# A change to a kernel

A Trainium2 kernel in raw Bass. Each change is traced through the code before it is run; then its result is given, and at the end why.

## The inputs

From the reference program:

~~~python
kernel_name = 'mk_audio_tower_d1_tok_audfeat1024_r4_bc4ad7'
~~~

The reference program's inputs, by name, type and shape:

~~~text
x: float32 [16, 750, 256]
L0_tok_h0: float32 [8]
L0_attn_qkv_weight: float32 [768, 256]
L0_attn_proj_weight: float32 [256, 256]
L0_attn_proj_bias: float32 [256]
L0_ffn_gate_w: float32 [8, 256]
L0_ffn_expert_w: float32 [8, 256, 256]
~~~

## The kernel

This version passes the check below. Parts that the changes do not touch are left out, as marked.

~~~python
from contextlib import ExitStack
import concourse.bass as bass
from concourse import mybir
F32 = mybir.dt.float32
F32R = mybir.dt.float32r
BF16 = mybir.dt.bfloat16
I32 = mybir.dt.int32
U32 = mybir.dt.uint32
ALU = mybir.AluOpType
ACT = mybir.ActivationFunctionType
AX_X = mybir.AxisListType.X
P = 128
C = 256
KC = C // P
TAPS = 8
GRP = 32
HD = 8
E = 8
# ... lines 19 to 24 stand in the diff
ROW = C + 3
RING = 8
WLEAD = RING - 1
# ... lines 28 to 34 stand in the diff
def audio_tower(nc, x, h0, wqkvT, wprojT, bias, gateT, wexpT, const_c, tap_c, out):
    B, N, _ = x.shape
    NL1 = (N + TAPS - 1) // 2
    NT = (NL1 + TAPS - 1) // 2
    NJ = NT // GRP
    NP = B // 2
    TT = 2 * NT // P
# ... lines 42 to 47 left out
    RANK = 448
    NG = C // GRP
    HPG = P // HD
    assert NT % GRP == 0 and (2 * NT) % P == 0 and TT == 3 and FIRST == 4 * GRP - LEAD
    assert FIRST + P * (NJ - 1) == N and NT == 3 * 64
    xp = x.rearrange("(s b) n c -> s n b c", b=2)
    out_rows = out.rearrange("b t c -> (b t) c")
    NTOK = B * NT
    assert NTOK == 3072
    sorted_rows = nc.dram_tensor("sorted_rows", (E * REGION, ROW), F32, kind="Internal").ap()
    with ExitStack() as ctx:
        def sb(name, shape, dt=F32):
            return ctx.enter_context(nc.sbuf_tensor(name, shape, dt))
        def sem(name):
            return ctx.enter_context(nc.semaphore(name))
        def two(name, shape, dt=F32):
            return [sb(f"{name}{i}", shape, dt) for i in range(2)]
        gate = sb("gate", [P, KC, E])
        wqkv_hi, wqkv_lo = sb("wqkv_hi", [P, KC, 3 * C], F32R), sb("wqkv_lo", [P, KC, 3 * C], F32R)
        wproj_hi, wproj_lo = sb("wproj_hi", [P, KC, C], F32R), sb("wproj_lo", [P, KC, C], F32R)
        wexp_hi, wexp_lo = sb("wexp_hi", [P, KC, E * C], F32R), sb("wexp_lo", [P, KC, E * C], F32R)
        bias_bc = sb("bias_bc", [P, C])
        consts = sb("consts", [P, NCONST])
        def const(name):
            return consts[:, CONSTS[name][0]:CONSTS[name][1]]
        ident = const("ident")
        mask = const("mask")
        taps = sb("taps", [MID, SPAN + GRP])
        h0_bc = sb("h0_bc", [MID, TAPS])
        stage = sb("stage", [P, E * C])
        tap_terms = stage[0:MID, 0:TAPS * (SPAN + GRP)].rearrange("p (k x) -> p k x", k=TAPS)
        wexp = stage[:, :]
        levels = sb("levels", [MID, 2 * P])
        second = sb("second", [MID, GRP])
        filt = sb("filt", [P, 3, GRP])
        eps_t = sb("eps_t", [P, 1])
        zero_row = sb("zero_row", [P, ROW])
        before = sb("before", [P, P], BF16)
        ones = sb("ones", [P, P], BF16)
        warm_rows = sb("warm_rows", [P, 512], BF16)
# ... lines 88 to 107 left out
        wproj = att[1][:, 0:KC, :]
        smax = two("smax", [P, TT])
        key = two("key", [P, TT * E])
        kmax = two("kmax", [P, TT])
        onehot = two("onehot", [P, TT * E], BF16)
        seen = two("seen", [P, E], BF16)
        seen_part = two("seen_part", [P, E], BF16)
# ... lines 115 to 128 stand in the diff
        y = [xb[1][:, i, :] for i in range(RING)]
        token = [sb(f"token{i}", [P, 1], U32) for i in range(RING)]
        sxn = [xn1[i % 2][:, i // 2, :] for i in range(4)]
        sT_hi = [xT_hi[i % 2][:, :, P * (i // 2):P * (i // 2 + 1)] for i in range(4)]
        sT_lo = [xT_lo[i % 2][:, :, P * (i // 2):P * (i // 2 + 1)] for i in range(4)]
# ... lines 134 to 139 stand in the diff
        x_loaded = [sem("x_loaded0"), sem("x_loaded1")]
        scattered = [sem("scattered0"), sem("scattered1")]
        srow_loaded = [sem(f"srow_loaded{i}") for i in range(RING)]
        y_stored = [sem(f"y_stored{i}") for i in range(RING)]
        names = """taps_loaded const_loaded wqkv_loaded wproj_loaded wexp_loaded margin_stored zero_ready id_start
            kv_ones levels_zero warm_rows_zero filt_terms filt_levels filt_ps filt_ready wqkv_hi_ready wqkv_split wproj_hi_ready wproj_split wexp_plus wexp_hi_ready wexp_split rank_consts
            conv_done h_ready hb_ready stats1_done var1_ready std1_ready rstd1_ready shift1_ready xn1_ready
# ... lines 147 to 150 left out
            seen_parts seen_ready rank_done place_ready pos_summed pos_ready id_ready total_done plan_step rows_planned plan_ready
            sxn_ready st_done sT_hi_ready sT_lo_ready expert_done y_ready""".split()
        S = {n: sem(n) for n in names}
        block = ctx.enter_context(nc.Block())
        def run_steps(eng, step):
            step(-1, 1, 1, now=False, prev=False, old=False)
            step(0, 0, 1, prev=False, old=False)
            step(1, 1, 2, old=False)
            step(2, 0, 2)
            with eng.Fori(1, NP // 2 - 1) as i:
                step(i * 2 + 1, 1, i + 2)
                step(i * 2 + 2, 0, i + 2)
            step(NP - 1, 1, NP // 2 + 1, nxt=False)
            step(NP, 0, NP // 2 + 1, nxt=False, now=False)
            step(NP + 1, 1, NP // 2 + 2, nxt=False, now=False, prev=False)
        def run_tiles(eng, tile):
            for j in range(-3, RING):
                tile(j, j % RING, j // RING)
            with eng.Fori(1, (TILES - 3) // RING) as i:
                for u in range(RING):
                    tile(i * RING + u, u, i)
            for j in range((TILES - 3) // RING * RING, TILES):
                tile(j, j % RING, j // RING)
        fetched = [0]
        def fetch(eng, n, offsets, max_val):
            fetched[0] += 1
            regs = [eng.alloc_register(f"offset{fetched[0]}_{i}") for i in range(n)]
            eng.load(regs, offsets)
# ... lines 179 to 184 stand in the diff
            sp.dma_start(h0_bc[:, :], h0.rearrange("(a k) -> a k", a=1).to_broadcast([MID, TAPS])).then_inc(S["taps_loaded"], 16)
            def load(s, a):
                xs = xp[s]
                sp.dma_start(xb[a][:, 0:Q:NJ, :], xs[0:P, :, :]).then_inc(x_loaded[a], 16)
                for b in range(2):
                    sp.dma_start(xb[a][:, NJ * b + 1:NJ * (b + 1), :],
                                 xs[FIRST:N, b, :].rearrange("(j p) c -> p j c", p=P)).then_inc(x_loaded[a], 16)
            load(0, 0)
            for k in range(KC):
                sp.dma_start(wqkv[k], wqkvT[k * P:(k + 1) * P, :]).then_inc(S["wqkv_loaded"], 16)
            load(1, 1)
            sp.dma_start(consts[:, :], const_c).then_inc(S["const_loaded"], 16)
            sp.dma_start(bias_bc[:, :], bias.rearrange("(a k) -> a k", a=1).to_broadcast([P, C])).then_inc(S["const_loaded"], 16)
            sp.dma_start(wproj, wprojT.rearrange("(k p) o -> p k o", p=P)).then_inc(S["wproj_loaded"], 16)
            sp.dma_start(gate[:, :, :], gateT.rearrange("(k p) o -> p k o", p=P)).then_inc(S["wproj_loaded"], 16)
            sp.wait_ge(S["filt_levels"], 1)
            sp.dma_start(wexp, wexpT[0:P, :]).then_inc(S["wexp_loaded"], 16)
            sp.wait_ge(S["zero_ready"], 1)
            margins = sorted_rows.rearrange("(e r) c -> r e c", r=REGION)[0:P, :, :]
            sp.dma_start(margins, zero_row[:, :].rearrange("p (a c) -> p a c", a=1).to_broadcast([P, E, ROW])).then_inc(S["margin_stored"], 16)
            def step(s, a):
                sp.wait_ge(S["conv_done"], s + 2)
                load(s + 3, 1 - a)
            step(-1, 1)
            step(0, 0)
            sp.wait_ge(S["wexp_split"], 1)
            sp.dma_start(wexp, wexpT[P:, :]).then_inc(S["wexp_loaded"], 16)
# ... lines 212 to 231 stand in the diff
        def _(pool):
            nc.gpsimd.memset(levels[:, :], 0.0).then_inc(S["levels_zero"], 1)
            nc.gpsimd.memset(warm_rows[:, :], 0.0).then_inc(S["warm_rows_zero"], 1)
            nc.gpsimd.memset(w_off[:, :], 0)
            nc.gpsimd.memset(r_off[:, :], 0)
            nc.gpsimd.memset(zero_row[:, :], 0.0).then_inc(S["zero_ready"], 1)
            for a in range(2):
# ... lines 239 to 242 left out
            nc.gpsimd.memset(ones[:, :], 1.0)
            pool.wait_ge(S["const_loaded"], 32)
            nc.gpsimd.tensor_copy(before[:, :], const("before"))
            nc.gpsimd.tensor_copy(seen[0][:, :], const("start")).then_inc(S["rank_consts"], 1)
            for a in range(2):
                nc.gpsimd.tensor_copy(row[a][:, :, TOKEN], const("ids")[:, TT * a:TT * a + TT]).then_inc(S["id_start"], 1)
            pool.wait_ge(S["id_start"], 2)
            pool.wait_ge(S["rank_consts"], 1)
            def step(s, a, turn, now=True, prev=True, nxt=True, old=True):
                n = 1 - a
                if isinstance(s, int) and s in (0, 1):
                    pool.wait_ge(S["wexp_loaded"], 16 * (s + 1))
                    own_channel = wexp.rearrange("p (e c) -> p e c", c=C)[:, :, s * P:(s + 1) * P]
                    nc.gpsimd.tensor_tensor(own_channel, own_channel, ident.rearrange("p (a c) -> p a c", a=1).to_broadcast([P, E, P]), ALU.add).then_inc(S["wexp_plus"], 1)
                if old:
                    pool.wait_ge(S["onehot_ready"], s - 1)
                    if not (isinstance(s, int) and s < 3):
                        pool.wait_ge(S["rank_done"], s - 2)
                    nc.gpsimd.tensor_tensor(seen_part[0][:, :], seen[a][:, :], onehot[a][:, 0:E], ALU.add).then_inc(S["seen_parts"], 1)
                    nc.gpsimd.tensor_tensor(seen_part[1][:, :], onehot[a][:, E:2 * E], onehot[a][:, 2 * E:], ALU.add).then_inc(S["seen_parts"], 1)
                    pool.wait_ge(S["seen_parts"], 2 * (s - 1))
                    nc.gpsimd.tensor_tensor(seen[n][:, :], seen_part[0][:, :], seen_part[1][:, :], ALU.add).then_inc(S["seen_ready"], 1)
                    pool.wait_ge(S["seen_ready"], s - 1)
                if prev:
                    if not (isinstance(s, int) and s < 3):
                        pool.wait_ge(scattered[n], 16 * TT * (turn - 2))
                    pool.nop(nofuse=True)
                    nc.gpsimd.tensor_scalar_add(row[n][:, :, TOKEN], row[n][:, :, TOKEN], float(2 * TT * P)).then_inc(S["id_ready"], 1)
                if old:
# ... lines 272 to 274 left out
                    for t in range(TT):
                        pool.indirect_dma_start(sorted_rows, bass.IndirectOffsetOnAxis(ap=pos[a][:, t:t + 1], axis=0),
                                                row[a][:, t, :], None, bounds_check=E * REGION - 1, oob_is_err=False
                                                ).then_inc(scattered[a], 16)
                if nxt:
                    pool.wait_ge(S["h_ready"], s + 2)
                    if prev:
                        pool.wait_ge(S["h2_ready"], 2 * s)
                    for t in range(TT):
                        ins = nc.gpsimd.tensor_tensor(hb[n][:, t * C:(t + 1) * C], h[n][:, t * C:(t + 1) * C],
                                                      bias_bc[:, :], ALU.add)
                    ins.then_inc(S["hb_ready"], 1)
            run_steps(pool, step)
            def tile(j, u, turn):
                if there(j):
                    pool.wait_ge(S["y_ready"], j + 1)
                    pool.nop(nofuse=True)
                    pool.indirect_dma_start(out_rows, bass.IndirectOffsetOnAxis(ap=token[u][:, 0:1], axis=0),
                                            y[u], None, bounds_check=NTOK - 1, oob_is_err=False
# ... lines 294 to 296 left out
        def _(act):
# ... lines 298 to 319 left out
            def step(s, a, turn, now=True, prev=True, nxt=True, old=True):
                n = 1 - a
                if nxt:
# ... lines 323 to 325 left out
                    if isinstance(s, int) and s == 0:
                        nc.scalar.activation(h[n][:, 0:2 * C], b6[:, :], ACT.Copy)
                        nc.scalar.activation(h[n][:, 2 * C:], first_tiles[2], ACT.Copy).then_inc(S["h_ready"], 1)
                    else:
                        nc.scalar.activation(h[n][:, :], conv_flat[:, 0:TT * C], ACT.Copy).then_inc(S["h_ready"], 1)
                if old and now:
# ... lines 332 to 336 left out
                if old and not now:
# ... lines 338 to 340 left out
                if nxt:
# ... lines 342 to 346 left out
                if isinstance(s, int) and s == 0:
# ... lines 348 to 350 left out
                if now:
                    act.wait_ge(S["kv_ones"], 4)
                    act.wait_ge(S["kv_done"], TT * s + 1)
                    nc.scalar.activation(kv[a][:, 0, :, 0:GRP], heads(b7[:, :]), ACT.Relu).then_inc(S["kv_ready"], 1)
# ... lines 355 to 362 left out
                    nc.scalar.activation(qT[a][:, 1, :], b7[:, 0:TT * P], ACT.Relu).then_inc(S["q1_ready"], 1)
                if isinstance(s, int) and s == 1:
                    experts_hi(1)
                if nxt:
                    act.wait_ge(S["t1_done"], s + 2)
                    nc.scalar.activation(xT_hi[n][:, :, :], tr_ps[:, :, 0:TT * P], ACT.Copy).then_inc(S["xT_hi_ready"], 1)
                if prev and (nxt or not now):
                    second_norm(s - 1, n)
            run_steps(act, step)
            def tile(j, u, turn):
# ... lines 373 to 375 left out
                    nc.scalar.activation(sT_hi[v], (b4, b5)[v % 2][:, 0:C].rearrange("p (k t) -> p k t", k=KC), ACT.Copy).then_inc(S["sT_hi_ready"], 1)
                if there(j + 3):
                    r, v = (u + 3) % RING, (u + 3) % 4
                    act.wait_ge(srow_loaded[r], 16 * (turn + 1 + (u + 3) // RING))
                    nc.scalar.activation(sxn[v], srow[r][:, 0:C], ACT.Identity, bias=srow[r][:, SHIFT:SHIFT + 1],
                                         scale=srow[r][:, RSTD:RSTD + 1]).then_inc(S["sxn_ready"], 1)
            run_tiles(act, tile)
# ... lines 383 to 389 stand in the diff
            dve.wait_ge(S["filt_terms"], TAPS)
            dve.wait_ge(S["levels_zero"], 1)
            terms = tap_terms.rearrange("p k x -> p x k")
            nc.vector.tensor_reduce(levels[:, 0:SPAN], terms[:, 0:SPAN, :], AX_X, ALU.add)
            nc.vector.tensor_reduce(second[:, :], terms[:, SPAN:, :], AX_X, ALU.add).then_inc(S["filt_levels"], 1)
            for k in range(KC):
                dve.wait_ge(S["wqkv_hi_ready"], k + 1)
                nc.vector.tensor_tensor(wqkv_lo[:, k, :], wqkv[k], wqkv_hi[:, k, :].bitcast(F32), ALU.subtract).then_inc(S["wqkv_split"], 1)
# ... lines 398 to 400 left out
            def mean_var(st, mv, cnt, done, ready):
                dve.wait_ge(S[done], TT * cnt)
                dve.nop(nofuse=True)
                for t in range(TT):
                    ins = nc.vector.bn_aggr(mv[:, t, :], st[:, t, :])
                ins.then_inc(S[ready], 1)
            def rstd_shift(mv, std, rstd, shift, cnt, std_ready, rstd_ready, shift_ready):
# ... lines 408 to 410 left out
                nc.vector.scalar_tensor_tensor(shift, mv[:, :, 0], -1.0, rstd, ALU.mult, ALU.mult).then_inc(S[shift_ready], 1)
            def second_rstd_shift(p, b):
                rstd_shift(mv2[b], std2[b], row[b][:, :, RSTD], row[b][:, :, SHIFT], p + 1, "std2_ready", "rstd2_ready", "shift2_ready")
            def divide(s, a):
                nds = [bank[:, 0:KC * (P + HPG)].rearrange("p (m e) -> p m e", e=P + HPG) for bank in (b7, b4, b5)]
# ... lines 416 to 421 left out
                for t, nd in enumerate(nds):
                    dve.wait_ge(S["rden_ready"], TT * s + t + 1)
                    ins = nc.vector.tensor_tensor(
                        att[a][:, t, :].rearrange("p (m g e) -> p m g e", m=KC, e=HD),
                        nd[:, :, 0:P].rearrange("p m (g e) -> p m g e", e=HD),
                        rden[a][:, t, :].rearrange("p (m g o) -> p m g o", m=KC, o=1).to_broadcast([P, KC, HPG, HD]),
                        ALU.mult)
                    ins.then_inc(S["att_ready"], 1)
            def choose(s, a):
                sc3 = b6[:, 0:TT * E].rearrange("p (t e) -> p t e", e=E)
                k3 = key[a][:, :].rearrange("p (t e) -> p t e", e=E)
                o3 = onehot[a][:, :].rearrange("p (t e) -> p t e", e=E)
                def spread(v):
                    return v[:, :].rearrange("p (t o) -> p t o", o=1).to_broadcast([P, TT, E])
                dve.wait_ge(S["score_done"], s - 1)
                nc.vector.tensor_reduce(smax[a][:, :], sc3, AX_X, ALU.max).then_inc(S["smax_ready"], 1)
# ... lines 438 to 440 left out
                nc.vector.tensor_tensor(key[a][:, :], key[a][:, :], const("tie"), ALU.mult).then_inc(S["key_ready"], 1)
                dve.wait_ge(S["key_ready"], s - 1)
                nc.vector.tensor_reduce(kmax[a][:, :], k3, AX_X, ALU.max).then_inc(S["kmax_ready"], 1)
                dve.wait_ge(S["kmax_ready"], s - 1)
                nc.vector.tensor_tensor(o3, k3, spread(kmax[a]), ALU.is_equal).then_inc(S["onehot_ready"], 1)
            def places(s, a):
                dve.wait_ge(S["rank_done"], s - 1)
                nc.vector.tensor_tensor(place[a][:, :], conv_ps[:, 1, RANK:RANK + TT * E], onehot[a][:, :], ALU.mult).then_inc(S["place_ready"], 1)
                dve.wait_ge(S["place_ready"], s - 1)
# ... lines 450 to 455 stand in the diff
                    dve.wait_ge(S["h_ready"], s + 2)
                    stats(lambda t: h[n][:, t * C:(t + 1) * C], stats1[n], s + 2, "stats1_done")
                    mean_var(stats1[n], mv1[n], s + 2, "stats1_done", "var1_ready")
                if prev:
                    for m, bank in enumerate((b4, b5)):
                        dve.wait_ge(S["attT_hi_ready"], KC * (s - 1) + m + 1)
                        nc.vector.tensor_tensor(attT_lo[n][:, m, :], bank[:, 0:TT * P], attT_hi[n][:, m, :].bitcast(F32), ALU.subtract).then_inc(S["attT_lo_ready"], 1)
                if prev and old and not now:
                    second_rstd_shift(s - 2, a)
                if nxt:
# ... lines 466 to 471 stand in the diff
                if isinstance(s, int) and s in (0, 2):
                    k = s // 2
                    dve.wait_ge(S["wexp_hi_ready"], k + 1)
                    nc.vector.tensor_tensor(wexp_lo[:, k, :], wexp, wexp_hi[:, k, :].bitcast(F32), ALU.subtract).then_inc(S["wexp_split"], 1)
                if now:
                    dve.wait_ge(S["vk_done"], s + 1)
                    vk = b6[:, 0:4 * (GRP + 1)].rearrange("p (i e) -> p i e", e=GRP + 1)
                    bd_all = bd[a][:, :, :, :].rearrange("p b m e -> p (b m) e")
                    nc.vector.tensor_tensor(bd_all[:, :, 0:P].rearrange("p i (g e) -> p i g e", e=GRP),
                                            vk[:, :, 0:GRP].rearrange("p i (a e) -> p i a e", a=1).to_broadcast([P, 4, P // GRP, GRP]),
# ... lines 482 to 489 stand in the diff
                        dve.wait_ge(scattered[n], 16 * TT * (turn - 2))
                    dve.wait_ge(S["proj_done"], 2 * s - 1)
                    nc.vector.tensor_tensor(row[n][:, 0:2, 0:C], b4[:, :].rearrange("p (t c) -> p t c", c=C),
                                            hb[n][:, 0:2 * C].rearrange("p (t c) -> p t c", c=C), ALU.add).then_inc(S["h2_ready"], 1)
                    dve.wait_ge(S["proj_done"], 2 * s)
                    nc.vector.tensor_tensor(row[n][:, 2, 0:C], b5[:, 0:C], hb[n][:, 2 * C:3 * C], ALU.add).then_inc(S["h2_ready"], 1)
                    dve.wait_ge(S["h2_ready"], 2 * s)
# ... lines 497 to 502 stand in the diff
                    dve.wait_ge(S["xT_hi_ready"], s + 2)
                    nc.vector.tensor_tensor(xT_lo[n][:, :, :], tr_ps[:, :, 0:TT * P], xT_hi[n][:, :, :].bitcast(F32), ALU.subtract).then_inc(S["xT_lo_ready"], 1)
                if prev and (nxt or not now):
                    second_rstd_shift(s - 1, n)
                if old and not now:
                    choose(s, a)
                    places(s, a)
# ... lines 510 to 550 stand in the diff
                    nc.vector.tensor_tensor(sT_lo[v], (b4, b5)[v % 2][:, 0:C].rearrange("p (k t) -> p k t", k=KC),
                                            sT_hi[v].bitcast(F32), ALU.subtract).then_inc(S["sT_lo_ready"], 1)
                if there(j):
                    if not (isinstance(j, int) and j < RING):
                        dve.wait_ge(y_stored[u], 16 * turn)
                    nc.vector.tensor_tensor(token[u][:, :], srow[u][:, TOKEN:TOKEN + 1], skip[:, bass.ds(j, 1)], ALU.add)
                    dve.wait_ge(S["expert_done"], j + 1)
                    nc.vector.tensor_tensor(y[u], (b6, b7)[u % 2][:, 0:C], srow[u][:, 0:C], ALU.add).then_inc(S["y_ready"], 1)
            run_tiles(dve, tile)
        @block.tensor
        def _(pe):
# ... lines 562 to 567 left out
            def conv(a, x_count, tiles):
                pe.wait_ge(x_loaded[a], x_count)
                def rows(q, further):
                    t, g = divmod(q, 4)
                    inner = 0 < q % NJ < NJ - 1
                    return nc.tensor.matmul(tiles[t][GRP * g:GRP * (g + 1), :],
# ... lines 574 to 576 left out
                for q, further in [(0, 0), (1, 0), (2, 0), (3, 0), (4, 0), (1, 1), (2, 1), (3, 1), (4, 1), (5, 0),
                                   (6, 0), (7, 0), (8, 0), (9, 0), (10, 0), (11, 0), (8, 1), (9, 1), (10, 1), (7, 1)]:
                    ins = rows(q, bool(further))
                ins.then_inc(S["conv_done"], 1)
            def flip(dst, src, s_ready, base):
                for t in range(TT):
                    pe.wait_ge(S[s_ready], base + t + 1)
                    for m in range(KC):
                        ins = nc.tensor.transpose(dst(m)[:, t * P:(t + 1) * P], src[:, t, m * P:(m + 1) * P], ident)
                return ins
            def split_product(o, lhsT, rhs):
                terms = [(l, r, k) for k in range(KC) for l, r in ((0, 0), (0, 1), (1, 0))]
                for i, (l, r, k) in enumerate(terms):
                    ins = nc.tensor.matmul(o, lhsT[l](k), rhs[r](k), start=i == 0, stop=i == len(terms) - 1)
                return ins
# ... lines 592 to 596 left out
            def scores(s, a):
                pe.wait_ge(S["x2T_ready"], s - 1)
                for t in range(TT):
                    for k in range(KC):
                        ins = nc.tensor.matmul(b6[:, t * E:(t + 1) * E], x2T[a][:, k, t * P:(t + 1) * P], gate[:, k, :],
                                               start=k == 0, stop=k == KC - 1)
                ins.then_inc(S["score_done"], 1)
# ... lines 604 to 606 left out
            def ranks(s, a):
                pe.wait_ge(S["onehot_ready"], s - 1)
                if not (isinstance(s, int) and s < 3):
                    pe.wait_ge(S["seen_ready"], s - 2)
                o = conv_ps[:, 1, RANK:RANK + TT * E]
                nc.tensor.matmul(o, before[:, :], onehot[a][:, :], start=True, stop=False)
                nc.tensor.matmul(o.rearrange("p (t e) -> p t e", e=E), ones[:, :],
                                 seen[a][:, :].rearrange("p (t e) -> p t e", t=1).to_broadcast([P, TT, E]), start=False, stop=False)
# ... lines 615 to 620 stand in the diff
                    conv(0, 48, conv_tiles)
                    conv(1, 48, first_tiles)
                    pe.wait_ge(S["const_loaded"], 32)
                    pe.wait_ge(S["rank_consts"], 1)
                    warm_up(3)
                elif isinstance(s, int) and s == 0:
                    pe.wait_ge(S["h_ready"], 2)
                elif nxt:
                    pe.wait_ge(S["h_ready"], s + 1)
                    if not (isinstance(s, int) and s < 3):
                        pe.wait_ge(S["place_ready"], s - 2)
                    conv(n, 48 * turn, conv_tiles)
                if old and now:
                    pe.wait_ge(S["xT_lo_ready"], s + 1)
                    second_norm_flip(s, a)
                if now:
                    if isinstance(s, int) and s == 0:
# ... lines 638 to 641 left out
                    keys_values(s, a, 0, b7)
                if prev:
                    if not now:
                        warm_up(9, b6)
                    pe.wait_ge(S["att_ready"], TT * s)
                    for m, bank in enumerate((b4, b5)):
                        for t in range(TT):
                            ins = nc.tensor.transpose(bank[:, t * P:(t + 1) * P], att[n][:, t, m * P:(m + 1) * P], ident)
                        ins.then_inc(S["at_done"], 1)
                if old and not now and not prev:
                    second_norm_flip(s, a)
                if now:
                    if old:
                        scores(s, a)
                    for t, bank in enumerate((b4, b5)):
# ... lines 657 to 662 stand in the diff
                        if m == 1:
                            pe.wait_ge(S["kv_ready"], TT * s + 1)
                        split_product(bank[:, 0:TT * P], [lambda k, w=w: w[:, k, m * P:(m + 1) * P] for w in (wqkv_hi, wqkv_lo)],
                                      [lambda k, x=x: x[:, k, :] for x in (xT_hi[a], xT_lo[a])]).then_inc(S["q_done"], 1)
                    pe.wait_ge(S["kv_ready"], TT * s + TT)
                    pe.wait_ge(S["q0_ready"], s + 1)
                    for b in range(2):
                        for m in range(KC):
                            i = KC * b + m
                            for k, seg in enumerate(((0, 1), (3, 2))[b]):
                                for g in range(4):
                                    ins = nc.tensor.matmul(b6[GRP * g:GRP * (g + 1), i * (GRP + 1):(i + 1) * (GRP + 1)],
                                                           kv[a][:, seg, 4 * m + g, 0:GRP], kv[a][:, seg, NG + 4 * m + g, :],
                                                           start=k == 0, stop=k == 1, tile_position=(0, GRP * g))
# ... lines 677 to 686 stand in the diff
                    if isinstance(s, int) and s == 1:
                        pe.wait_ge(S["wproj_split"], 1)
                    pe.wait_ge(S["attT_lo_ready"], KC * s)
                    for t in range(TT):
                        o = b4[:, t * C:(t + 1) * C] if t < 2 else b5[:, 0:C]
                        ins = split_product(o, [lambda k, x=x: x[:, k, t * P:(t + 1) * P] for x in (attT_hi[n], attT_lo[n])],
                                            [lambda k, w=w: w[:, k, :] for w in (wproj_hi, wproj_lo)])
                        if t > 0:
                            ins.then_inc(S["proj_done"], 1)
                if old and not now:
                    if prev:
                        second_norm_flip(s, a)
                        scores(s, a)
                        warm_up(5, b7)
                    ranks(s, a)
                if nxt:
                    flip(lambda m: tr_ps[:, m, :], xn1[n], "xn1_ready", TT * (s + 1)).then_inc(S["t1_done"], 1)
                if isinstance(s, int) and s == -1:
                    warm_up(8)
                if now:
                    pe.wait_ge(S["bd_ready"], s + 1)
                    pe.wait_ge(S["q1_ready"], s + 1)
                    for t, bank in enumerate((b7, b4, b5)):
                        if prev and t > 0:
                            pe.wait_ge(S["h2_ready"], 2 * (s - 1) + t)
                        for m in range(KC):
                            o = bank[:, m * (P + HPG):(m + 1) * (P + HPG)]
                            if t == 1:
                                for b in range(2):
                                    ins = nc.tensor.matmul(o[64 * b:64 * b + 64, :], qT[a][:, m, P + 64 * b:P + 64 * b + 64],
                                                           bd[a][:, b, m, :], start=True, stop=True, tile_position=(0, 64 * b))
                            else:
                                ins = nc.tensor.matmul(o, qT[a][:, m, t * P:(t + 1) * P], bd[a][:, t // 2, m, :],
# ... lines 720 to 730 stand in the diff
            offsets = [None] * (RING - 1) + fetch(pe, 1, w_off[0:1, WLEAD:WLEAD + 1], (E - 1) * C)
            def tile(j, u, turn):
                if there(j + 2):
                    v = (u + 2) % 4
                    pe.wait_ge(S["sxn_ready"], j + 3)
                    if not (isinstance(j, int) and j < 0):
                        pe.wait_ge(S["sT_lo_ready"], j + 1)
                    for m in range(KC):
                        ins = nc.tensor.transpose((b4, b5)[v % 2][:, m * P:(m + 1) * P], sxn[v][:, m * P:(m + 1) * P], ident)
# ... lines 740 to 745 stand in the diff
                    if not (isinstance(j, int) and j < 1):
                        pe.wait_ge(S["y_ready"], j)
                    pe.wait_ge(S["sT_lo_ready"], j + 2)
                    split_product((b6, b7)[v % 2][:, 0:C], [lambda k, x=x: x[:, k, :] for x in (sT_hi[v], sT_lo[v])],
                                  [lambda k, x=x: x[:, k, bass.ds(off, C)] for x in (wexp_hi, wexp_lo)]).then_inc(S["expert_done"], 1)
            run_tiles(pe, tile)
_INS = ['x', 'L0_tok_h0', 'L0_attn_qkv_weight', 'L0_attn_proj_weight', 'L0_attn_proj_bias', 'L0_ffn_gate_w', 'L0_ffn_expert_w']
_OUTS = [((16, 192, 256), 'float32')]
def kernel(**inputs):
    import numpy as _np
# ... lines 756 to 758 left out
    put = {
        "x": inputs["x"],
        "h0": inputs["L0_tok_h0"],
        "wqkvT": _np.transpose(inputs["L0_attn_qkv_weight"]),
        "wprojT": _np.transpose(inputs["L0_attn_proj_weight"]),
        "bias": inputs["L0_attn_proj_bias"],
        "gateT": _np.transpose(inputs["L0_ffn_gate_w"]),
        "wexpT": _np.transpose(inputs["L0_ffn_expert_w"], (2, 0, 1)).reshape(C, E * C),
    }
    mid = _np.arange(2 * (GRP - 1) + TAPS)[:, None]
    tap = _np.concatenate([_np.arange(4 * (GRP - 1) + 3 * (TAPS - 1) + 1)[None, :] - 2 * mid, mid - 2 * _np.arange(GRP)[None, :]], axis=1)
    put_tap = _np.where((tap >= 0) & (tap < TAPS), tap, -1).astype(_np.float32)
    lane = _np.arange(P)[:, None]
    e = _np.arange(E)
    columns = {
        "ident": lane == _np.arange(P),
        "mask": _np.concatenate([lane // HD == _np.arange(P) // HD, lane // HD == _np.arange(P // HD)], axis=1),
        "tie": _np.tile(_np.arange(E, 0, -1), 3),
# ... lines 777 to 783 stand in the diff
        "base": e * REGION + P,
        "lane": lane,
    }
    packed = _np.zeros((P, NCONST), _np.float32)
    for name, (lo, hi) in CONSTS.items():
        packed[:, lo:hi] = columns[name]
    put["const_c"] = packed
# ... lines 791 to 793 left out
    for name, a in put.items():
        a = _np.ascontiguousarray(a)
        arrays[f"in_{name}_dram"] = a
        args.append(nc.dram_tensor(f"in_{name}_dram", a.shape, _mybir.dt.from_np(a.dtype), kind="ExternalInput").ap())
    for i, (shape, dtype) in enumerate(_OUTS):
        dt = _mybir.dt.from_np(_np.dtype(dtype))
# ... lines 800 to 803 left out
~~~

## The check

Each version is built for the chip and then run in the instruction-level simulator with its race detector on. The run must end, and the outputs must be finite and agree with the reference within bounds. A version can fail by a data race, a semaphore race, a deadlock, NaN or inf, wrong values, a read of memory that it has not written, or a refusal by the build. The simulator fills memory that was never written with NaN and refuses most reads of bytes that still belong to an earlier tile.

## Change 1, to the kernel above

~~~diff
--- before.py
+++ after.py
@@ -19,6 +19,9 @@
 EPS = 1e-5
 DEN_EPS = 1e-15
 TILES = 3072 // P + E - 1
+EARLY = -((E * (P - 1) - (3072 - 2 * 384)) // P)
+ROUND = 1.5 * 2 ** 23
+HALF = 0.5 - 0.5 / P
 REGION = 3072 + P
 BIG = 1 << 20
 RSTD, SHIFT, TOKEN = C, C + 1, C + 2
@@ -28,7 +31,7 @@
 CONSTS = {}
 _at = 0
 for _name, _width in (("ident", P), ("mask", P + P // HD), ("tie", 3 * E), ("ids", 2 * 3), ("start", E), ("before", P),
-                      ("full", 3072 // P), ("upto", E * E), ("tile", TILES), ("rows", TILES), ("base", E), ("lane", 1)):
+                      ("upto", E * E), ("tile", TILES), ("rows", TILES), ("base", E), ("lane", 1)):
     CONSTS[_name] = (_at, _at + _width)
     _at += _width
 NCONST = _at
@@ -115,14 +118,12 @@
         place = two("place", [P, TT * E])
         pos_sum = two("pos_sum", [P, TT])
         pos = two("pos", [P, TT], U32)
-        count, full_tiles, ends, starts = (sb(n, [P, E]) for n in ("count", "full_tiles", "ends", "starts"))
-        first_row, last_row = sb("first_row", [P, E]), sb("last_row", [P, E])
-        more = sb("more", [P, E, NTOK // P])
+        count, part, tiles, ends, starts = (sb(n, [P, E]) for n in ("count", "part", "tiles", "ends", "starts"))
+        first_row, last_row, begin = (sb(n, [P, E]) for n in ("first_row", "last_row", "begin"))
+        first_jump, last_jump = sb("first_jump", [P, E]), sb("last_jump", [P, E])
         upto = sb("upto", [P, E, E])
-        past = sb("past", [P, TILES, E + 1])
-        own = sb("own", [P, TILES, E])
-        own_first, own_last = sb("own_first", [P, TILES, E]), sb("own_last", [P, TILES, E])
-        expert, row_at, row_end, row_from, twice = (sb(n, [P, TILES]) for n in ("expert", "row_at", "row_end", "row_from", "twice"))
+        past, jumped, last_jumped = (sb(n, [P, TILES - EARLY, E]) for n in ("past", "jumped", "last_jumped"))
+        expert, row_at, row_end, row_from, twice = (sb(n, [P, TILES - EARLY]) for n in ("expert", "row_at", "row_end", "row_from", "twice"))
         w_off, r_off = sb("w_off", [P, WLEAD + TILES + 2], I32), sb("r_off", [P, TILES + 1], I32)
         skip = sb("skip", [P, TILES])
         srow = [xb[0][:, :, :].rearrange("p q c -> p (q c)")[:, ROW * i:ROW * (i + 1)] for i in range(RING)]
@@ -134,6 +135,7 @@
         banks = [ctx.enter_context(nc.psum_tensor(f"bank{i}", [P, 2, 512], F32)) for i in range(2)]
         conv_ps, tr_ps = banks
         conv_flat = conv_ps[:, :, :].rearrange("p a b -> p (a b)")
+        total = conv_ps[:, 0, 0:E]
         conv_tiles = [conv_flat[:, t * C:(t + 1) * C] for t in range(TT)]
         b4, b5, b6, b7 = [ctx.enter_context(nc.psum_tensor(f"ps{i}", [P, 512], F32)) for i in range(4, 8)]
         first_tiles = [b6[:, 0:C], b6[:, C:2 * C], b7[:, 0:C]]
@@ -179,6 +181,7 @@
             return [eng.snap(r, donate=True, min_val=0, max_val=max_val) for r in regs]
         def there(k):
             return not isinstance(k, int) or 0 <= k < TILES
+        assert RING <= EARLY <= 2 * RING and 3 * RING <= TILES <= 4 * RING
         @block.sync
         def _(sp):
             sp.dma_start(taps[:, :], tap_c).then_inc(S["taps_loaded"], 16)
@@ -212,20 +215,24 @@
             with sp.Fori(0, NP // 2 - 2) as i:
                 step(i * 2 + 1, 1)
                 step(i * 2 + 2, 0)
+            def load_rows(k0, tiles, read_before):
+                starts_at = fetch(sp, tiles, r_off[0:1, bass.ds(k0, tiles)], (E - 1) * REGION + NTOK)
+                for k in range(k0, k0 + tiles):
+                    if read_before:
+                        sp.wait_ge(S["y_ready"], k - (RING - 1))
+                    sp.dma_start(srow[k % RING], sorted_rows[bass.ds(starts_at[k - k0], P), :]).then_inc(srow_loaded[k % RING], 16)
             sp.wait_ge(S["rows_planned"], 1)
             sp.wait_ge(S["margin_stored"], 16)
             for a in range(2):
+                sp.wait_ge(scattered[a], 16 * TT * (NP // 2 - 1))
+            load_rows(0, RING, False)
+            load_rows(RING, EARLY - RING, True)
+            sp.wait_ge(S["rows_planned"], 2)
+            for a in range(2):
                 sp.wait_ge(scattered[a], 16 * TT * NP // 2)
-            def load_rows(k0, tiles, read_before):
-                starts_at = fetch(sp, tiles, r_off[0:1, bass.ds(k0, tiles)], (E - 1) * REGION + NTOK)
-                for u in range(tiles):
-                    if read_before:
-                        sp.wait_ge(S["y_ready"], k0 + u - (RING - 1))
-                    sp.dma_start(srow[u], sorted_rows[bass.ds(starts_at[u], P), :]).then_inc(srow_loaded[u], 16)
-            load_rows(0, RING, False)
-            with sp.Fori(1, TILES // RING) as i:
-                load_rows(i * RING, RING, True)
-            load_rows(TILES // RING * RING, TILES % RING, True)
+            load_rows(EARLY, 2 * RING - EARLY, True)
+            load_rows(2 * RING, RING, True)
+            load_rows(3 * RING, TILES - 3 * RING, True)
             for u in range(RING):
                 sp.wait_ge(y_stored[u], 16 * ((TILES - u + RING - 1) // RING))
         @block.gpsimd
@@ -383,7 +390,9 @@
         @block.vector
         def _(dve):
             nc.vector.memset(eps_t[:, :], EPS)
-            nc.vector.memset(past[:, :, 0:1], 1.0)
+            for jump in (first_jump, last_jump):
+                nc.vector.memset(jump[:, E - 1:], 0.0)
+            nc.vector.memset(skip[:, 0:EARLY], 0.0)
             dve.wait_ge(S["taps_loaded"], 32)
             for k in range(TAPS):
                 nc.vector.tensor_scalar(tap_terms[:, k, :], taps[:, :], float(k), h0_bc[:, k:k + 1], ALU.is_equal, ALU.mult).then_inc(S["filt_terms"], 1)
@@ -450,6 +459,50 @@
                 nc.vector.tensor_reduce(pos_sum[a][:, :], place[a][:, :].rearrange("p (t e) -> p t e", e=E), AX_X, ALU.add).then_inc(S["pos_summed"], 1)
                 dve.wait_ge(S["pos_summed"], s - 1)
                 nc.vector.tensor_copy(pos[a][:, :], pos_sum[a][:, :]).then_inc(S["pos_ready"], 1)
+            links = [0]
+            def link(ins):
+                links[0] += 1
+                ins.then_inc(S["plan_step"], 1)
+                dve.wait_ge(S["plan_step"], links[0])
+            def over(v, n, m):
+                return v.rearrange("p (a m) -> p a m", a=1).to_broadcast([P, n, m])
+            def each(v, n, m):
+                return v.rearrange("p (n a) -> p n a", a=1).to_broadcast([P, n, m])
+            def plan_rows(n, begins, half, turn):
+                dve.wait_ge(S["total_done"], turn)
+                nc.vector.tensor_scalar_add(last_row[:, :], total, -float(P))
+                link(nc.vector.tensor_tensor(count[:, :], total, begins, ALU.subtract))
+                link(nc.vector.tensor_scalar(part[:, :], count[:, :], 1.0 / P, half, ALU.mult, ALU.add))
+                link(nc.vector.tensor_scalar(tiles[:, :], part[:, :], ROUND, ROUND, ALU.add, ALU.subtract))
+                link(nc.vector.tensor_tensor(upto[:, :, :], over(tiles[:, :], E, E), const("upto").rearrange("p (e f) -> p e f", f=E), ALU.mult))
+                link(nc.vector.tensor_reduce(ends[:, :], upto[:, :, :], AX_X, ALU.add))
+                nc.vector.tensor_tensor(past[:, 0:n, :], over(ends[:, :], n, E), each(const("tile")[:, 0:n], n, E), ALU.is_le)
+                link(nc.vector.tensor_tensor(starts[:, :], ends[:, :], tiles[:, :], ALU.subtract))
+                link(nc.vector.scalar_tensor_tensor(first_row[:, :], starts[:, :], -float(P), begins, ALU.mult, ALU.add))
+                link(nc.vector.tensor_tensor(first_jump[:, 0:E - 1], first_row[:, 1:], first_row[:, 0:E - 1], ALU.subtract))
+                link(nc.vector.tensor_tensor(jumped[:, 0:n, :], past[:, 0:n, :], over(first_jump[:, :], n, E), ALU.mult))
+                link(nc.vector.tensor_reduce(row_at[:, 0:n], jumped[:, 0:n, :], AX_X, ALU.add))
+                link(nc.vector.scalar_tensor_tensor(row_at[:, 0:n], row_at[:, 0:n], first_row[:, 0:1], const("rows")[:, 0:n], ALU.add, ALU.add))
+            def plan_weights(n, first, turn):
+                link(nc.vector.tensor_reduce(expert[:, 0:n], past[:, 0:n, :], AX_X, ALU.add))
+                nc.vector.tensor_scalar(w_off[:, WLEAD + first:WLEAD + first + n], expert[:, 0:n], float(E - 1), float(C), ALU.min, ALU.mult).then_inc(S["plan_ready"], 1)
+            def plan_early_offsets():
+                nc.vector.tensor_copy(r_off[:, 0:EARLY], row_at[:, 0:EARLY]).then_inc(S["rows_planned"], 1)
+            def plan_early_weights():
+                plan_weights(EARLY, 0, 1)
+                link(nc.vector.tensor_scalar_min(starts[:, :], starts[:, :], float(EARLY)))
+                link(nc.vector.scalar_tensor_tensor(tiles[:, :], ends[:, :], float(EARLY), starts[:, :], ALU.min, ALU.subtract))
+                link(nc.vector.scalar_tensor_tensor(begin[:, :], tiles[:, :], float(P), const("base"), ALU.mult, ALU.add))
+            def plan_late_offsets():
+                n = TILES - EARLY
+                link(nc.vector.tensor_tensor(last_jump[:, 0:E - 1], last_row[:, 1:], last_row[:, 0:E - 1], ALU.subtract))
+                link(nc.vector.tensor_tensor(last_jumped[:, :, :], past[:, :, :], over(last_jump[:, :], n, E), ALU.mult))
+                link(nc.vector.tensor_reduce(row_end[:, :], last_jumped[:, :, :], AX_X, ALU.add))
+                link(nc.vector.scalar_tensor_tensor(row_from[:, :], row_end[:, :], last_row[:, 0:1], row_at[:, :], ALU.add, ALU.min))
+                nc.vector.tensor_copy(r_off[:, EARLY:TILES], row_from[:, :]).then_inc(S["rows_planned"], 1)
+                link(nc.vector.tensor_tensor(twice[:, :], row_at[:, :], row_from[:, :], ALU.subtract))
+                link(nc.vector.tensor_scalar(skip[:, EARLY:TILES], twice[:, :], const("lane"), float(BIG), ALU.is_gt, ALU.mult))
+                plan_weights(n, EARLY, 2)
             def step(s, a, turn, now=True, prev=True, nxt=True, old=True):
                 n = 1 - a
                 if nxt:
@@ -466,6 +519,10 @@
                     rstd_shift(mv1[n], std1[n], rstd1[n][:, :], shift1[n][:, :], s + 2, "std1_ready", "rstd1_ready", "shift1_ready")
                 if old and now:
                     choose(s, a)
+                    places(s, a)
+                    if not nxt:
+                        plan_rows(EARLY, const("base"), -HALF, 1)
+                        plan_early_offsets()
                 if isinstance(s, int) and s == 0:
                     dve.wait_ge(S["wproj_hi_ready"], 1)
                     nc.vector.tensor_tensor(wproj_lo[:, :, :], wproj, wproj_hi[:, :, :].bitcast(F32), ALU.subtract).then_inc(S["wproj_split"], 1)
@@ -482,8 +539,6 @@
                                             mask[:, 0:P].rearrange("p (a g e) -> p a g e", a=1, e=GRP).to_broadcast([P, 4, P // GRP, GRP]), ALU.mult)
                     nc.vector.tensor_tensor(bd_all[:, :, P:], mask[:, P:].rearrange("p (a e) -> p a e", a=1).to_broadcast([P, 4, HPG]),
                                             vk[:, :, GRP:].to_broadcast([P, 4, HPG]), ALU.mult).then_inc(S["bd_ready"], 1)
-                if old and now:
-                    places(s, a)
                 if prev:
                     dve.wait_ge(S["hb_ready"], s)
                     if not (isinstance(s, int) and s < 3):
@@ -497,6 +552,7 @@
                     stats(lambda t: row[n][:, t, 0:C], stats2[n], s, "stats2_done")
                 if now and not nxt:
                     divide(s, a)
+                    plan_early_weights()
                 if prev:
                     mean_var(stats2[n], mv2[n], s, "stats2_done", "var2_ready")
                 if nxt:
@@ -510,41 +566,10 @@
                 if now and nxt:
                     divide(s, a)
             run_steps(dve, step)
-            steps = [0]
-            def link(ins):
-                steps[0] += 1
-                ins.then_inc(S["plan_step"], 1)
-                dve.wait_ge(S["plan_step"], steps[0])
-            def over(v, n, m):
-                return v.rearrange("p (a m) -> p a m", a=1).to_broadcast([P, n, m])
-            def each(v, n, m):
-                return v.rearrange("p (n a) -> p n a", a=1).to_broadcast([P, n, m])
-            F = NTOK // P
-            total = b7[:, 0:E]
-            dve.wait_ge(S["total_done"], 1)
-            nc.vector.tensor_scalar_add(last_row[:, :], total, -float(P))
-            link(nc.vector.tensor_tensor(count[:, :], total, const("base"), ALU.subtract))
-            link(nc.vector.tensor_tensor(more[:, :, :], each(count[:, :], E, F), over(const("full"), E, F), ALU.is_gt))
-            link(nc.vector.tensor_reduce(full_tiles[:, :], more[:, :, :], AX_X, ALU.add))
-            link(nc.vector.tensor_tensor(upto[:, :, :], over(full_tiles[:, :], E, E), const("upto").rearrange("p (e f) -> p e f", f=E), ALU.mult))
-            link(nc.vector.tensor_reduce(ends[:, :], upto[:, :, :], AX_X, ALU.add))
-            link(nc.vector.tensor_tensor(starts[:, :], ends[:, :], full_tiles[:, :], ALU.subtract))
-            nc.vector.scalar_tensor_tensor(first_row[:, :], starts[:, :], -float(P), const("base"), ALU.mult, ALU.add)
-            link(nc.vector.tensor_tensor(past[:, :, 1:], over(ends[:, :], TILES, E), each(const("tile"), TILES, E), ALU.is_le))
-            link(nc.vector.tensor_tensor(own[:, :, :], past[:, :, 0:E], past[:, :, 1:], ALU.subtract))
-            nc.vector.tensor_tensor(own_first[:, :, :], own[:, :, :], over(first_row[:, :], TILES, E), ALU.mult)
-            link(nc.vector.tensor_tensor(own_last[:, :, :], own[:, :, :], over(last_row[:, :], TILES, E), ALU.mult))
-            nc.vector.tensor_reduce(row_at[:, :], own_first[:, :, :], AX_X, ALU.add)
-            link(nc.vector.tensor_reduce(row_end[:, :], own_last[:, :, :], AX_X, ALU.add))
-            link(nc.vector.tensor_tensor(row_at[:, :], row_at[:, :], const("rows"), ALU.add))
-            link(nc.vector.tensor_tensor(row_from[:, :], row_at[:, :], row_end[:, :], ALU.min))
-            nc.vector.tensor_copy(r_off[:, 0:TILES], row_from[:, :]).then_inc(S["rows_planned"], 1)
-            nc.vector.tensor_reduce(expert[:, :], past[:, :, 1:], AX_X, ALU.add)
-            link(nc.vector.tensor_tensor(twice[:, :], row_at[:, :], row_from[:, :], ALU.subtract))
-            nc.vector.tensor_scalar(w_off[:, WLEAD:WLEAD + TILES], expert[:, :], float(E - 1), float(C), ALU.min, ALU.mult)
-            nc.vector.tensor_scalar(skip[:, :], twice[:, :], const("lane"), float(BIG), ALU.is_gt, ALU.mult).then_inc(S["plan_ready"], 1)
-            dve.wait_ge(S["plan_ready"], 1)
+            plan_rows(TILES - EARLY, begin[:, :], HALF, 2)
             def tile(j, u, turn):
+                if isinstance(j, int) and j == 0:
+                    plan_late_offsets()
                 if there(j + 1):
                     v = (u + 1) % 4
                     dve.wait_ge(S["sT_hi_ready"], j + 2)
@@ -615,6 +640,12 @@
                 nc.tensor.matmul(o[:, E:].rearrange("p (t e) -> p t e", e=E), ones[:, :],
                                  onehot[a][:, 0:E].rearrange("p (t e) -> p t e", t=1).to_broadcast([P, TT - 1, E]), start=False, stop=False)
                 nc.tensor.matmul(o[:, 2 * E:], ones[:, :], onehot[a][:, E:2 * E], start=False, stop=True).then_inc(S["rank_done"], 1)
+            def totals(a):
+                pe.wait_ge(S["h_ready"], NP)
+                nc.tensor.matmul(total, ones[:, :], seen[a][:, :], start=True, stop=False)
+                for t in range(TT):
+                    ins = nc.tensor.matmul(total, ones[:, :], onehot[a][:, t * E:(t + 1) * E], start=False, stop=t == TT - 1)
+                ins.then_inc(S["total_done"], 1)
             def step(s, a, turn, now=True, prev=True, nxt=True, old=True):
                 n = 1 - a
                 if isinstance(s, int) and s == -1:
@@ -657,6 +688,12 @@
                         if prev:
                             pe.wait_ge(S["attT_lo_ready"], KC * (s - 1) + t + 1)
                         keys_values(s, a, t + 1, bank)
+                    if old:
+                        if nxt:
+                            pe.wait_ge(S["h_ready"], s + 2)
+                        ranks(s, a)
+                        if not nxt:
+                            totals(a)
                     for m, bank in enumerate((b6, b7)):
                         if m == 0 and old:
                             pe.wait_ge(S["eq_ready"], s - 1)
@@ -677,10 +714,6 @@
                     ins.then_inc(S["vk_done"], 1)
                 elif old and not prev:
                     scores(s, a)
-                if old and now:
-                    if nxt:
-                        pe.wait_ge(S["h_ready"], s + 2)
-                    ranks(s, a)
                 if prev:
                     if not now:
                         warm_up(5, b6)
@@ -720,11 +753,7 @@
                                                        start=True, stop=True)
                         ins.then_inc(S["vkq_done"], 1)
             run_steps(pe, step)
-            last = (NP - 1) % 2
-            nc.tensor.matmul(b7[:, 0:E], ones[:, :], seen[last][:, :], start=True, stop=False)
-            for t in range(TT):
-                ins = nc.tensor.matmul(b7[:, 0:E], ones[:, :], onehot[last][:, t * E:(t + 1) * E], start=False, stop=t == TT - 1)
-            ins.then_inc(S["total_done"], 1)
+            totals((NP - 1) % 2)
             pe.wait_ge(S["plan_ready"], 1)
             pe.wait_ge(S["wexp_split"], KC)
             warm_up(7)
@@ -740,6 +769,8 @@
                     ins.then_inc(S["st_done"], 1)
                 if there(j + 1):
                     if u == 0:
+                        if not (isinstance(j, int) and j == 0):
+                            pe.wait_ge(S["plan_ready"], 2)
                         offsets[:] = fetch(pe, RING, w_off[0:1, bass.ds(WLEAD + 1 + j, RING)], (E - 1) * C)
                     v = (u + 1) % 4
                     off = offsets[u]
@@ -777,7 +808,6 @@
         "ids": lane + P * _np.arange(6) - 6 * P,
         "start": e * (REGION // P) + 1,
         "before": lane < _np.arange(P),
-        "full": P * _np.arange(3072 // P),
         "upto": (_np.arange(E)[None, :] <= e[:, None]).reshape(-1),
         "tile": _np.arange(TILES),
         "rows": P * _np.arange(TILES),
~~~

### Trace

1. Hunks in order.
- Constants: adds EARLY, ROUND, HALF and drops "full" from CONSTS.
- SBUF: new `part`, `tiles`, `begin`, `first_jump`, `last_jump`, `jumped`, `last_jumped`. `past` and the row arrays become TILES-EARLY wide. `more` and `own*` go.
- PSUM: `total` moves from b7 to `conv_ps[:, 0, 0:E]`.
- SP: two-stage loads, static after 2*RING, using `rows_planned` 1/2 and `scattered` 144/192.
- DVE: new memsets; plan functions; `places` moves directly behind `choose`; early plan at s=7, late plan at tile 0.
- PE: `ranks` moves before the q products; `totals` runs twice; `plan_ready` 2 is waited at later fetches.
- Host: "full" removed.

2. Constants. TILES=31. EARLY = -((1016-2304)//128) = 11. The assert holds: 8<=11<=16 and 24<=31<=32. Eleven tiles must be full after 2304 tokens: the sum of floors is at least (2304-1016)/128 = 10.06, hence at least 11. The late remainder is 3072-1408 = 1664 rows. Its ceilings total at most (1664+1016)/128, so 20, which equals TILES-EARLY.

3. Rounding. Early `part` is q + r/128 - 0.49609, within ±0.4961 of q for r=0..127, so adding and subtracting 1.5*2^23 gives the floor. Late: r=0 gives q+0.496, so q; r=1 gives q+0.5039, so q+1; that is the ceiling. VectorE computes in fp32 (the Trainium skill, "VectorE: DVE Perf Modes"), with unit spacing at that size.

4. Which pairs does the first total count? At s=7, a=1, `seen[1]` holds pairs 0..4 and `onehot[1]` pair 5, giving 2304 tokens. At s=9, `seen[1]` holds 0..6 and `onehot[1]` holds pair 7. Both match.

5. Can Pool overwrite `seen[1]` while `totals` reads it? `rank_done` is incremented before `totals`, so `rank_done>=6` at Pool step 8 does not protect it. Pool also waits `onehot_ready>=7`, from `choose(8)`, which DVE reaches only after `dve.wait_ge(S["total_done"], 1)`. `onehot[1]` is rewritten in `choose(9)`, also later. Closed.

6. `total` in PSUM bank 0. The last conv (pair 7, s=6) is copied by ACT with `h_ready` = 8, and `totals` waits `h_ready>=NP`. DVE reads it twice in the early plan. The second `totals` follows `ranks(9)`, which needs `onehot_ready>=8`, after those reads. Ranks use bank 1. The default bank of `warm_up` is not printed; `warm_up(3)` runs while both conv results are unread, so it cannot sensibly be a conv bank, b6 or b7.

7. Moved `ranks` and `places`: is there a cycle? In step s DVE blocks in `places` for `rank_done>=s-1`. Before it PE needs `place_ready>=s-2`, `att_ready>=TT*s` (divide of s-1), `xT_lo_ready>=s+1` (step s-1), and `attT_lo_ready` up to t+1, produced before `choose`. `ranks` needs `onehot_ready>=s-1`, which `choose` gives, and `h_ready>=s+2`, which follows this step's conv. Parts of `keys_values` are left out; the printed waits show no cycle. For s=3, `seen_ready>=1` comes from Pool step 2.

8. `pos[a]` is now written earlier; can the scatter of step s-2 still read it? At s=4, DVE step 3 already waited `scattered[0]>=48`; at s=9, step 8 waited `scattered[1]>=144`. Ordered. `ranks(8)` overwrites bank 1 only after `choose(8)`, behind `places(7)`.

9. SP's wait for `scattered[a]>=144`: can pair 6 or 7 fill the count? Pool at s=7 waits `scattered[0]` for 48*(5-2)=144 before issuing pair 6, and at s=8 `scattered[1]` for 144 before pair 7. So 144 means exactly pairs 0,2,4 or 1,3,5 have landed, the full-count rule in the Trainium skill, "DMA: Bandwidth & Descriptors".

10. Do early reads of `sorted_rows` meet the scatters of pairs 6 and 7? Tiles 0..10 lie wholly below each expert's count after pair 5; later positions are at or above it. The bytes are disjoint. Would a detector using whole tensors object? The previous kernel already leaves several scatters into this tensor unordered against each other, so whole-tensor treatment of the scatters would already flag it.

11. Row offsets. `first_jump[e]` telescopes: `row_at = first_row[0] + sum(past*jump) + 128k = first_row[expert]+128k`. For all eight experts past, the zero last column leaves expert 7. Then `row_at>=total7`, `row_from=total7-128`, and twice>=128 exceeds every lane: all skipped. Maximum offset 22400+3072 equals the fetch bound; minimum `last_row[0]` is 0 or more.

12. Handover. `starts=min(starts,11)`, `tiles=min(ends,11)-starts`, `begin=base+128*tiles`. Late row_at starts at `begin`; `min` with `last_row` may reach back into early or margin rows, and those lanes get BIG through `skip`. `skip[:,0:11]` is memset; 11:31 is written at tile 0 before the first token read. No token is lost or doubled.

13. Unwritten operands? `jump[:,7:]` is memset, the rest written before use. Late widths are 20, equal to the tensors; early slices are 11. Each plan chain is linked; unlinked `last_row` and `past` have later linked instructions on the same queue. `total` is the only PSUM input of its instructions.

14. Weight offsets. The first fetch needs tile 0; at j=0 the fetch takes tiles 1..8, all early. At j=8 it takes 9..16 after `plan_ready>=2`; at j=24, 25..32, inside the 40-wide `w_off`, whose last two Pool zeroed. DVE writes w_off[18:38) while PE's early reads stop at 16. No overlap.

15. k=8..10 wait `y_ready>=1..3`, needing only the rows of tiles 0..4, already loaded. The late copy comes in tile 0 before its y, so `rows_planned` 2 arrives. Then 11..15, 16..23, 24..30: 31 loads. Slot k%8 is free by `y_ready>=k-7`. SP registers rise from 23 to 31 fetched; no printed limit decides this.

16. PE now passes `plan_ready>=1` long before DVE plans the rest. Are the tile-phase aliases safe? srow in xb[0]: conv pair 6 ended at s=5. sxn in xn1: ACT saw `t1_done` 8. sT in xT_hi/lo: written after `st_done`, behind PE's steps. b4..b6: `onehot_ready>=8` follows DVE's reads of h2 and scores.

17. Weighing: no fault is certain or found. The riskiest new access is the early load of `sorted_rows` beside the last scatters, closed by `sp.wait_ge(scattered[a], 16 * TT * (NP // 2 - 1))` and disjoint rows. Residual doubt is detector granularity and SP registers. Forecast: it passes.

Verdict before the run: it passes the check (chance of passing: 83 in 100).

### Result

The version passed the check.

## Why change 1 passed

A near version failed with a data race:

~~~text
PsumBankConflict: PSUM bank conflict (core 0): DVE READ(bank0) and the earlier PE WRITE(bank0) both use PSUM bank 1, partitions 0-31, and nothing orders them: the earlier instruction is PE instruction #980 and engine DVE is only synchronized with PE instructions through #976.
Prior Instruction I-2791 :  PE Matmult out=[dt.float32@bank0_set+984:[[1024, 128], [1, 8]]] in=[dt.bfloat16@onehot1_set+16:[[24, 128], [1, 8]], dt.bfloat16@ones_set:[[128, 128], [1, 128]]] start_tensor_calc=False stop_tensor_calc=True tile_size=(128, 128) tile_position=(0, 0)  update:S[total_done]++1
[cut]
~~~

From that version to this one:

~~~diff
--- before.py
+++ after.py
@@ -136,5 +136,5 @@
         conv_ps, tr_ps = banks
         conv_flat = conv_ps[:, :, :].rearrange("p a b -> p (a b)")
-        total = conv_ps[:, 1, RANK + TT * E:RANK + (TT + 1) * E]
+        total = conv_ps[:, 0, 0:E]
         conv_tiles = [conv_flat[:, t * C:(t + 1) * C] for t in range(TT)]
         b4, b5, b6, b7 = [ctx.enter_context(nc.psum_tensor(f"ps{i}", [P, 512], F32)) for i in range(4, 8)]
@@ -642,4 +642,5 @@
                 nc.tensor.matmul(o[:, 2 * E:], ones[:, :], onehot[a][:, E:2 * E], start=False, stop=True).then_inc(S["rank_done"], 1)
             def totals(a):
+                pe.wait_ge(S["h_ready"], NP)
                 nc.tensor.matmul(total, ones[:, :], seen[a][:, :], start=True, stop=False)
                 for t in range(TT):
~~~

The easiest place to break was PSUM under the new early totals. At s=7 PE runs `ranks(s, a)` and then `totals(a)`, while DVE in `places` reads `conv_ps[:, 1, RANK:RANK + TT * E]` after waiting only for `rank_done`.

In the near version `total` lay in that same bank 1: offset 984 is 512 + 472, and 472 is RANK + TT * E. `totals` issues four matmuls after the one that raises `rank_done`. That fits the message: DVE is synchronized through #976, and the conflicting write is #980, which raises `total_done`. The columns are disjoint, but the Trainium skill's PSUM page gives the rule by bank and 32-partition quadrant, as the message does. The message does not say which of the two `totals` calls it was, nor print the DVE instruction; the `places` read is likely.

`total = conv_ps[:, 0, 0:E]` removes the overlap. In bank 0, ACT's last conv copy is covered by `h_ready` = 8. The added `pe.wait_ge(S["h_ready"], NP)` states this, though `ranks` at s=6 already waits `s + 2` = 8. DVE reads `total` after `total_done`, and the second `totals` follows `onehot_ready` 8, hence the early reads. Bank 0 without the added wait: not run.

On a chip. No chip run of this version is shown, and a pass in the simulator leaves that open.

The trace in hindsight. The forecast was right. Step 6 decided it: `total` in bank 0, "Ranks use bank 1", ACT's copy covered by `h_ready` 8, the second write behind `onehot_ready>=8`. It did not spell out that DVE's `places` read runs beside `totals`, which is what makes the separate bank necessary, and step 17 ranked the early row loads as riskier. Steps 6 and 7 rested partly on left-out lines (the default bank of `warm_up`, parts of `keys_values`); step 10 guessed at the detector's granularity. The pass settles, for the check, that granularity and the 31 SP registers of step 15.

To carry over. When a matmul group is added right after one whose result another engine reads on its own semaphore, compare PSUM banks and quadrants rather than columns: the earlier semaphore does not cover the added writes.
